# A change to a kernel

A Trainium2 kernel in raw Bass. Each change is traced through the code before it is run; then its result is given, and at the end why.

## The inputs

From the reference program:

~~~python
kernel_name = 'mk_decoder_postln_d2_seqx_r8_fd1e64'
~~~

The reference program's inputs, by name, type and shape:

~~~text
x: float32 [32, 128, 128]
ctx_1024: float32 [32, 128, 128]
L0_attn_Wq: float32 [128, 128]
L0_attn_bq: float32 [128]
L0_attn_Wk: float32 [128, 128]
L0_attn_bk: float32 [128]
L0_attn_Wv: float32 [128, 128]
L0_attn_bv: float32 [128]
L0_attn_Wo: float32 [128, 128]
L0_attn_bo: float32 [128]
L0_attn_orf: float32 [32, 8]
L0_xattn_Wq: float32 [128, 128]
L0_xattn_bq: float32 [128]
L0_xattn_Wk: float32 [128, 128]
L0_xattn_bk: float32 [128]
L0_xattn_Wv: float32 [128, 128]
L0_xattn_bv: float32 [128]
L0_xattn_Wo: float32 [128, 128]
L0_xattn_bo: float32 [128]
L0_ffn_w1_w: float32 [512, 128]
L0_ffn_w1_s: float32 [512]
L0_ffn_w2_w: float32 [512, 128]
L0_ffn_w2_s: float32 [512]
L0_ffn_h1_w: float32 [512, 512]
L0_ffn_h1_s: float32 [512]
L0_ffn_h2_w: float32 [512, 512]
L0_ffn_h2_s: float32 [512]
L0_ffn_w3_w: float32 [128, 512]
L0_ffn_w3_s: float32 [128]
L1_attn_w_q: float32 [16, 8]
L1_attn_b_q: float32 [16, 8]
L1_attn_w_k: float32 [16, 8]
L1_attn_b_k: float32 [16, 8]
L1_attn_v_w: float32 [128, 128]
L1_attn_out_w: float32 [128, 128]
L1_xattn_Wq: float32 [128, 128]
L1_xattn_Wk: float32 [128, 128]
L1_xattn_Wv: float32 [128, 128]
L1_xattn_Wo: float32 [128, 128]
L1_xattn_bo: float32 [128]
L1_ffn_router_w: float32 [8, 128]
L1_ffn_w1: float32 [8, 128, 512]
L1_ffn_w2: float32 [8, 512, 128]
~~~

## The kernel

This version passes the check below. Parts that the changes do not touch are left out, as marked.

~~~python
from contextlib import ExitStack
import concourse.bass as bass
from concourse import mybir
ALU = mybir.AluOpType
ACT = mybir.ActivationFunctionType
F32 = mybir.dt.float32
F32R = mybir.dt.float32r
BF16 = mybir.dt.bfloat16
AX_X = mybir.AxisListType.X
P = 128
NB = 32
H = 16
DK = 8
# ... lines 14 to 18 left out
    def at(self, k):
        return Tile(self.i, self.off + k)
# ... lines 21 to 26 left out
    def buf(self, m):
        return self.off % m
    def lap(self, m):
        return (4 // m) * self.i + self.off // m
def run_slots(eng, slot, first, last, laps=7):
    for t in range(first, 4):
# ... lines 33 to 38 left out
def done(eng, sem, tile, per=1, part=None):
    eng.wait_ge(sem, per * tile.n + (per if part is None else part))
def freed(eng, sem, tile, m, per=1):
    before = tile.at(-m)
    if before.there:
        done(eng, sem, before, per)
# ... lines 45 to 51 left out
def products(pe, out, w_high, w_low, x_high, x_low, start=True, stop=True):
    passes = ((w_high, x_high), (w_high, x_low), (w_low, x_high))
    for k, (w, x) in enumerate(passes):
        mm = pe.matmul(out, w.bitcast(F32R), x.bitcast(F32R), start=start and k == 0, stop=stop and k == 2)
    return mm
class Phase:
# ... lines 58 to 60 left out
    def sb(self, name, shape, dt=F32):
        return self.ctx.enter_context(self.nc.sbuf_tensor(f"{self.name}_{name}", shape, dt))
    def ps(self):
        return self.banks.pop(0)
    def sem(self, name, n=None):
        if n is not None:
            return [self.sem(f"{name}{k}") for k in range(n)]
        self.sems.append(self.nc.alloc_semaphore(f"{self.name}_{name}"))
        return self.sems[-1]
# ... lines 70 to 73 left out
        self.nc.clear_and_free_semaphores(self.sems)
        self.nc.all_engine_barrier()
def softmax_attention(nc, name, banks, x_in, kv_in, x_out, w_qkvo, b_qk, b_vo, ident, head_of_row):
    ph = Phase(nc, name, banks)
# ... lines 78 to 100 stand in the diff
        o_tok = sb("o_tok", [P, 2, P]); oT = sb("oT", [P, 2, P])
        z = sb("z", [P, 2, P]); mark = sb("mark", [P, 1]); stats = sb("stats", [P, 2, 6]); mv = sb("mv", [P, 2, 2])
        vare = sb("vare", [P, 2, 1]); rstd = sb("rstd", [P, 2, 1]); y_t = sb("y", [P, 4, P])
        p_tr = ps()
        p_pj = ps()
        p_mx = [ps(), ps()]
        p_st = [ps(), ps()]
        p_pv = ps()
        p_on = ps()
        first = sem("ident_loaded"); consts = sem("consts_loaded"); ready = sem("consts_ready"); blank = sem("blanks_ready")
        xl, cl, rl = sem("x_loaded", 4), sem("c_loaded", 4), sem("xr_loaded", 2)
# ... lines 112 to 118 stand in the diff
        s_oT = sem("o_transposed"); s_oc = sem("o_copied"); s_y = sem("y_projected")
        s_xb = sem("residual_ready"); s_z = sem("z_ready"); s_bs = sem("stats_ready")
        s_mv = sem("mean_var_ready"); s_ve = sem("var_eps_ready"); s_rs = sem("rstd_ready")
# ... lines 122 to 124 left out
        def _(sp):
            sp.dma_start(idn[:, :], ident).then_inc(first, 16)
# ... lines 127 to 138 left out
                if o.there:
                    done(sp, s_ln, o)
                    sp.dma_start(x_out[o.n], y_t[:, o.buf(4), :]).then_inc(stored[o.buf(4)], 16)
# ... lines 142 to 154 stand in the diff
            pool.wait_ge(consts, n_consts)
            def slot(t):
                n = t.at(-3)
# ... lines 158 to 163 left out
                    pool.tensor_tensor(rstd[:, n.buf(2), :], vare[:, n.buf(2), :], half[:, :],
                                       ALU.pow).then_inc(s_rs, 1)
                k = t.at(2)
# ... lines 167 to 176 stand in the diff
                    freed(pool, s_z, r, 2)
                    pool.tensor_tensor(xb_t[:, r.buf(2), :], xr_t[:, r.buf(2), :], bo_s,
                                       ALU.add).then_inc(s_xb, 1)
            run_slots(pool, slot, -2, NB + 3)
        @block.tensor
        def _(pe):
            pe.wait_ge(first, 16)
            def slot(t):
                a = t.at(2)
# ... lines 186 to 192 stand in the diff
                v = t.at(-1)
                if v.there:
                    done(pe, s_ex, v, 4)
                    freed(pe, s_o1, v, 1)
                    for k in range(4):
                        for c in range(4):
                            h = 4 * c + k
                            mm = pe.matmul(p_pv[32 * c:32 * c + 32, k * P:(k + 1) * P], va[:, v.buf(4), h, :],
                                           probs[:, v.buf(2), h, :], start=True, stop=True)
                    mm.then_inc(s_pv, 1)
# ... lines 203 to 209 stand in the diff
                        done(pe, s_z, t.at(-3))
                    elif a.at(-1).there:
                        done(pe, s_v, a.at(-1))
                        done(pe, s_k, a.at(-1))
                    loaded(pe, cl, a)
                    xT, cT = xT_t[:, a.buf(2), :], c_t[:, a.buf(4), :]
                    pe.matmul(p_pj[:, 0:P], wq_s, xT, start=True, stop=True)
                    pe.matmul(p_pj[:, P:2 * P], wk_s, cT, start=True, stop=True)
# ... lines 218 to 231 stand in the diff
                    rows_scores(0)
                    rows_scores(1)
                o = t.at(-2)
                if o.there:
                    done(pe, s_ot, o)
# ... lines 237 to 248 stand in the diff
                            done(pe, s_ex, t, 4, g - 1)
                        elif t.at(-1).there:
# ... lines 251 to 260 stand in the diff
                if m.there:
                    done(pe, s_mx, m, 4)
                    if o.there:
# ... lines 264 to 270 stand in the diff
                        done(pe, s_v, a)
                        done(pe, s_k, a)
                    else:
                        done(pe, s_z, o.at(-1))
                    pe.matmul(p_pj[:, 0:P], oT[:, o.buf(2), :], wo_s, start=True, stop=True).then_inc(s_y, 1)
                if v.there:
                    done(pe, s_o1, v)
                    freed(pe, s_ot, v, 1)
                    for k in range(4):
                        mm = pe.transpose(p_on[:, k * P:(k + 1) * P], o1[:, v.buf(2), k, :], idn[:, :])
                    mm.then_inc(s_on, 1)
            run_slots(pe, slot, -2, NB + 2)
        @block.scalar
        def _(act):
            act.dma_start(w_s[:, :, :], w_qkvo).then_inc(consts, 16)
            if b_qk is not None:
                act.dma_start(b_s[:, :], b_qk).then_inc(consts, 16)
# ... lines 288 to 294 stand in the diff
                a = t.at(2)
                if a.there:
                    done(act, s_tr, a)
                    freed(act, s_pj, a, 2)
                    act.copy(xT_t[:, a.buf(2), :], p_tr[:, 0:P]).then_inc(s_xc, 1)
                    if a.opens:
                        act.wait_ge(consts, n_consts)
# ... lines 302 to 312 stand in the diff
                        act.copy(kT[:, a.buf(2), :], p_pj[:, P:2 * P]).then_inc(s_k, 1)
                if t.there:
                    freed(act, s_pv, t, 2)
                    for g in range(4):
                        done(act, s_st, t, 4, g + 1)
                        act.activation(probs[:, t.buf(2), 4 * g:4 * g + 4, :], p_st[g % 2][:, :], ACT.Exp,
                                       scale=float(DK) ** -0.5).then_inc(s_ex, 1)
# ... lines 320 to 329 stand in the diff
                    done(dve, s_pv, v)
                    freed(dve, s_on, v, 2)
                    dve.tensor_copy(o1[:, v.buf(2), :, :], p_pv[:, :]).then_inc(s_o1, 1)
                a = t.at(2)
# ... lines 334 to 339 stand in the diff
                        dve.tensor_tensor(va[:, a.buf(4), :, 0:DK], vin,
                                          bv_s.rearrange("p (h d) -> p h d", d=DK), ALU.add).then_inc(s_v, 1)
                    else:
                        dve.tensor_copy(va[:, a.buf(4), :, 0:DK], vin).then_inc(s_v, 1)
# ... lines 344 to 350 stand in the diff
                    freed(dve, s_mt, m, 2)
                    maxima(0)
                    maxima(1)
                n = t.at(-3)
                if n.there:
# ... lines 356 to 358 left out
                    dve.tensor_scalar(y_t[:, n.buf(4), :], z[:, n.buf(2), :], mv[:, n.buf(2), 0:1],
                                      rstd[:, n.buf(2), :], ALU.subtract, ALU.mult).then_inc(s_ln, 1)
                o = t.at(-2)
                if o.there:
                    done(dve, s_oT, o)
                    freed(dve, s_y, o, 2)
                    dve.tensor_copy(oT[:, o.buf(2), :], p_tr[:, 0:P]).then_inc(s_oc, 1)
                if m.there:
                    maxima(2)
# ... lines 368 to 376 stand in the diff
                    freed(dve, s_ln, o, 2)
                    dve.tensor_tensor(z[:, o.buf(2), :], p_pj[:, 0:P], xb_t[:, o.buf(2), :], ALU.add).then_inc(s_z, 1)
                    done(dve, s_z, o)
# ... lines 380 to 384 left out
                if v.there:
# ... lines 386 to 388 left out
                    dve.reciprocal(rden[:, v.buf(2), :, :], on[:, :, :, DK]).then_inc(s_rd, 1)
                    done(dve, s_rd, v)
                    freed(dve, s_oT, v, 2)
                    dve.tensor_tensor(o_tok[:, v.buf(2), :].rearrange("p (c k d) -> p k c d", c=4, k=4),
                                      on[:, :, :, 0:DK],
                                      rden[:, v.buf(2), :, :].unsqueeze(3).broadcast_to([P, 4, 4, DK]),
                                      ALU.mult).then_inc(s_ot, 1)
            run_slots(dve, slot, -2, NB + 3)
def trig_attention(nc, name, banks, x_in, x_out, w_qk, b_qk, quarter, wv, wo, ident, head_of_row16, causal):
# ... lines 398 to 402 left out
    with ph:
        sb, ps, sem = ph.sb, ph.ps, ph.sem
        idn = sb("idn", [P, P])
        hmask = sb("hmask", [P, 8])
# ... lines 407 to 414 left out
        x_t = sb("x", [P, 4, P]); one = sb("one", [P, 8]); x2 = sb("x2", [P, 2, 2, 8, 2, DK]); xr_t = sb("xr", [P, 2, P]); xT = sb("xT", [P, 2, P])
# ... lines 416 to 418 left out
        kd = sb("kd", [P, 2, H, P])
        va = sb("va", [P, 4, H, 32])
        probs = sb("probs", [P, 2, H, P])
# ... lines 422 to 425 left out
        p_tr, p_oT, p_pj = ps(), ps(), ps()
        p_st = [ps(), ps(), ps()]
        p_pv, p_on = ps(), ps()
        first = sem("ident_loaded"); consts = sem("consts_loaded"); ready = sem("consts_ready"); blank = sem("blanks_ready")
# ... lines 430 to 432 left out
        s_sn = sem("sines_ready"); s_kd = sem("kd_ready")
        s_pj = sem("v_projected"); s_v = sem("v_ready")
        s_st = sem("scores"); s_mk = sem("probs_masked"); s_ex = sem("exp_done"); s_pv = sem("pv_done")
# ... lines 436 to 442 left out
        def _(sp):
            sp.dma_start(idn[:, :], ident).then_inc(first, 16)
# ... lines 445 to 460 left out
        def _(pool):
            pool.memset(va[:, :, :, :], 0.0).then_inc(blank, 1)
            pool.wait_ge(blank, 1)
            pool.memset(va[:, :, :, DK:DK + 1], 1.0).then_inc(blank, 1)
            pool.memset(half[:, :], -0.5).then_inc(blank, 1)
            pool.memset(eps[:, :], EPS_LN).then_inc(blank, 1)
            pool.memset(one[:, :], 1.0).then_inc(blank, 1)
            pool.wait_ge(blank, 5)
            def slot(t):
# ... lines 470 to 479 left out
                if a.there:
                    loaded(pool, xl, a)
                    freed(pool, s_tr, a, 2)
                    for f in range(2):
                        pool.tensor_tensor(x2[:, a.buf(2), f],
                                           x_t[:, a.buf(4), 64 * f:64 * f + 64].rearrange("p (h d) -> p h d", d=DK)
                                           .unsqueeze(2).broadcast_to([P, 8, 2, DK]),
                                           one[:, :].unsqueeze(2).unsqueeze(3).broadcast_to([P, 8, 2, DK]),
                                           ALU.mult).then_inc(s_x2, 1)
                k = t.at(1)
                if k.there:
                    if k.opens:
                        pool.wait_ge(consts, n_consts)
                    done(pool, s_sn, k)
                    freed(pool, s_st, k, 2, 4)
                    for f in range(2):
                        pool.tensor_tensor(kd[:, k.buf(2), 8 * f:8 * f + 8, :],
                                           sn[:, k.buf(4), 2 + f, :].unsqueeze(1).broadcast_to([P, 8, P]),
                                           hmask[:, :].unsqueeze(2).broadcast_to([P, 8, P]),
                                           ALU.mult).then_inc(s_kd, 1)
            run_slots(pool, slot, -5, NB + 3, 6)
        @block.tensor
        def _(pe):
            pe.wait_ge(first, 16)
            def slot(t):
                a = t.at(4)
                if a.there:
# ... lines 507 to 510 left out
                    for f in range(2):
                        pe.transpose(p_tr[:, f * P:(f + 1) * P],
                                     x2[:, a.buf(2), f].rearrange("p h c d -> p (h c d)"), idn[:, :])
                    pe.transpose(p_tr[:, 2 * P:3 * P], x_t[:, a.buf(4), :], idn[:, :]).then_inc(s_tr, 1)
                def scores(g):
# ... lines 516 to 519 left out
                    if g >= 2:
                        pe.matmul(p_st[g % 3][:, :], idn_b[:, :], tri4[:, :, :], start=True, stop=False,
                                  skip_group_check=True)
                    for j in range(4):
                        h = 4 * g + j
                        mm = pe.matmul(p_st[g % 3][:, j * P:(j + 1) * P], kd[:, t.buf(2), h, :],
                                       sn[:, t.buf(4), h // 8, :], start=(g < 2), stop=True, skip_group_check=True)
                    mm.then_inc(s_st, 1)
# ... lines 528 to 532 left out
                if o.there:
                    done(pe, s_ot, o)
                    freed(pe, s_oc, o, 1)
                    pe.transpose(p_oT[:, 0:P], o_tok[:, o.buf(2), :], idn[:, :]).then_inc(s_oT, 1)
                w = t.at(3)
                if w.there:
                    if w.opens:
                        pe.wait_ge(consts, n_consts)
                        pe.wait_ge(blank, 5)
                        pe.wait_ge(ready, 8)
# ... lines 543 to 547 left out
                    pe.matmul(p_pj[:, 0:P], xT[:, w.buf(2), :], wv_s[:, :], start=True, stop=True).then_inc(s_pj, 1)
                v = t.at(-1)
                if v.there:
# ... lines 551 to 553 left out
                    for k in range(4):
                        for c in range(4):
                            h = 4 * c + k
                            mm = pe.matmul(p_pv[32 * c:32 * c + 32, k * P:(k + 1) * P], va[:, v.buf(4), h, :],
                                           probs[:, v.buf(2), h, :], start=True, stop=True)
                    mm.then_inc(s_pv, 1)
# ... lines 560 to 562 left out
                if o.there:
# ... lines 564 to 568 left out
                    pe.matmul(p_pj[:, 0:P], oT[:, o.buf(2), :], wo_s[:, :], start=True, stop=True).then_inc(s_y, 1)
                if v.there:
                    done(pe, s_o1, v)
                    freed(pe, s_ot, v, 1)
                    for k in range(4):
                        mm = pe.transpose(p_on[:, k * P:(k + 1) * P], o1[:, v.buf(2), k, :], idn[:, :])
                    mm.then_inc(s_on, 1)
            run_slots(pe, slot, -4, NB + 2, 6)
        @block.scalar
        def _(act):
            for dst, src in ((w_s, w_qk), (b_s, b_qk), (quar, quarter), (tri, causal), (hmask, head_of_row16),
                             (wv_s, wv), (wo_s, wo)):
                act.dma_start(dst[:, :], src).then_inc(consts, 16)
            def slot(t):
                a = t.at(4)
                if a.there:
                    done(act, s_tr, a)
                    freed(act, s_pj, a, 2)
                    act.copy(xT[:, a.buf(2), :], p_tr[:, 2 * P:3 * P]).then_inc(s_xc, 1)
                def exps(g):
                    done(act, s_st, t, 4, g + 1)
                    act.activation(probs[:, t.buf(2), 4 * g:4 * g + 4, :], p_st[g % 3][:, :], ACT.Exp,
                                   scale=float(2 * DK) ** -0.5).then_inc(s_ex, 1)
# ... lines 592 to 596 left out
                if v.there:
                    done(act, s_pv, v)
                    freed(act, s_on, v, 2)
                    act.copy(o1[:, v.buf(2), :, :], p_pv[:, :]).then_inc(s_o1, 1)
# ... lines 601 to 604 left out
                if t.off % 2 == 0 and b.there:
# ... lines 606 to 609 left out
                    first = b.at(-1).buf(4)
# ... lines 611 to 614 left out
        def _(dve):
            dve.wait_ge(consts, n_consts)
            dve.wait_ge(first, 16)
            dve.wait_ge(blank, 5)
            dve.scalar_tensor_tensor(wa[:, :], w_s[:, :], -1.0, w_s[:, :], ALU.mult, ALU.max).then_inc(ready, 1)
            dve.wait_ge(ready, 1)
            dve.tensor_scalar(wa[:, :], wa[:, :], 1.0, None, ALU.add).then_inc(ready, 1)
            dve.wait_ge(ready, 2)
            dve.reciprocal(wr[:, :], wa[:, :]).then_inc(ready, 1)
            dve.wait_ge(ready, 3)
            dve.tensor_scalar(sc[:, :], wr[:, :], 1.0 / STEP, None, ALU.mult).then_inc(ready, 1)
            dve.tensor_scalar(keep[:, :], tri[:, :], 0.0, None, ALU.is_equal).then_inc(ready, 1)
            dve.tensor_copy(idn_b[:, :], idn[:, :]).then_inc(ready, 1)
            dve.tensor_copy(tri4[:, :, :], tri[:, :].unsqueeze(1).broadcast_to([P, 4, P])).then_inc(ready, 1)
            dve.tensor_scalar(bi[:, :], b_s[:, :], 1.0 / STEP, quar[:, :], ALU.mult, ALU.add).then_inc(ready, 1)
            dve.wait_ge(ready, 8)
            def slot(t):
                a = t.at(4)
                if a.there:
# ... lines 634 to 636 left out
                    for f in range(4):
                        dve.tensor_scalar(u[:, a.buf(2), f, :], p_tr[:, (f % 2) * P:(f % 2 + 1) * P], sc[:, f:f + 1],
                                          bi[:, f:f + 1], ALU.mult, ALU.add).then_inc(s_u, 1)
# ... lines 640 to 645 left out
                if w.there:
                    done(dve, s_pj, w)
                    freed(dve, s_pv, w, 4)
                    dve.tensor_copy(va[:, w.buf(4), :, 0:DK],
                                    p_pj[:, 0:P].rearrange("p (h d) -> p h d", d=DK)).then_inc(s_v, 1)
                if t.there:
                    for g in range(2):
                        done(dve, s_ex, t, 4, g + 1)
                        pr = probs[:, t.buf(2), 4 * g:4 * g + 4, :]
                        dve.tensor_tensor(pr, pr, keep[:, :].unsqueeze(1).broadcast_to([P, 4, P]),
                                          ALU.mult).then_inc(s_mk, 1)
                n = t.at(-3)
                if n.there:
# ... lines 659 to 661 left out
                    dve.tensor_scalar(y_t[:, n.buf(4), :], z[:, n.buf(2), :], mv[:, n.buf(2), 0:1],
                                      rstd[:, n.buf(2), :], ALU.subtract, ALU.mult).then_inc(s_ln, 1)
                if o.there:
# ... lines 665 to 667 left out
                    dve.tensor_tensor(z[:, o.buf(2), :], p_pj[:, 0:P], xr_t[:, o.buf(2), :], ALU.add).then_inc(s_z, 1)
# ... lines 669 to 675 left out
                if v.there:
# ... lines 677 to 679 left out
                    dve.reciprocal(rden[:, v.buf(2), :, :], on[:, :, :, DK]).then_inc(s_rd, 1)
                    done(dve, s_rd, v)
                    freed(dve, s_oT, v, 2)
                    dve.tensor_tensor(o_tok[:, v.buf(2), :].rearrange("p (c k d) -> p k c d", c=4, k=4),
                                      on[:, :, :, 0:DK],
                                      rden[:, v.buf(2), :, :].unsqueeze(3).broadcast_to([P, 4, 4, DK]),
                                      ALU.mult).then_inc(s_ot, 1)
                if a.there:
# ... lines 688 to 692 left out
                    dve.tensor_scalar(lap[:, b], nr[:, b], 1.0 / LUT, ROUND, ALU.mult, ALU.add).then_inc(s_lp, 1)
                    done(dve, s_lp, a)
                    dve.tensor_scalar(off[:, b], lap[:, b], ROUND, -float(LUT), ALU.subtract, ALU.mult).then_inc(s_of, 1)
# ... lines 696 to 699 left out
def linear_attention(nc, name, banks, x_in, x_out, w_qkvo, b_qk, b_vo, feat_norm, ident, own_head):
    M = 32
    G = 4
    VW = DK + 1
    root = float(DK) ** -0.25
    ph = Phase(nc, name, banks)
    with ph:
        sb, ps, sem = ph.sb, ph.ps, ph.sem
        idn = sb("idn", [P, P]); own = sb("own", [P, H, VW])
# ... lines 709 to 711 left out
        bq_s, bk_s = b_s[:, 0:1], b_s[:, 1:2]
# ... lines 713 to 723 left out
        qT = sb("qT", [P, 2, P]); qs = sb("qs", [P, 2, P]); kT = sb("kT", [P, 2, P]); ks = sb("ks", [P, 2, P])
# ... lines 725 to 730 left out
        p_tr, p_oT, p_pj, p_y = ps(), ps(), ps(), ps()
        p_zq, p_zk, p_kv, p_on = ps(), ps(), ps(), ps()
        first = sem("ident_loaded"); consts = sem("consts_loaded"); ready = sem("feat_ready"); blank = sem("blanks_ready")
        xl, rl, stored = sem("x_loaded", 4), sem("xr_loaded", 2), sem("y_stored", 4)
        s_tr = sem("x_transposed"); s_xc = sem("x_copied"); s_pj = sem("qkv_projected")
        s_q = sem("q_and_k_ready"); s_v = sem("v_ready"); s_zq = sem("zq_done"); s_zk = sem("zk_done")
# ... lines 737 to 746 left out
        def _(sp):
            sp.dma_start(idn[:, :], ident).then_inc(first, 16)
# ... lines 749 to 764 left out
        def _(pool):
            pool.memset(va[:, :, :, DK:DK + 1], 1.0).then_inc(blank, 1)
            pool.memset(half[:, :], -0.5).then_inc(blank, 1)
# ... lines 768 to 788 left out
        def _(pe):
            pe.wait_ge(first, 16)
            def slot(t):
# ... lines 792 to 796 left out
                if t.there:
                    done(pe, s_ee, t)
                    freed(pe, s_kc, t, 1)
                    for g in range(G):
                        mm = pe.matmul(p_kv[:, 4 * g * VW:4 * (g + 1) * VW], ek[:, t.buf(2), g * P:(g + 1) * P],
# ... lines 802 to 830 left out
                if t.there:
# ... lines 832 to 834 left out
                    for g in range(G):
                        mm = pe.matmul(p_on[:, 4 * g * VW:4 * (g + 1) * VW], eq[:, t.buf(2), g, :],
                                       kvm[:, t.buf(2), 4 * g:4 * g + 4, :], start=True, stop=True)
                    mm.then_inc(s_on, 1)
                if b.there:
                    done(pe, s_q, b, 4)
                    freed(pe, s_eq, b, 1)
                    for g in range(G):
                        out = p_zq[:, g * P:(g + 1) * P]
                        pe.matmul(out, ft[:, g * P:(g + 1) * P], qT[:, b.buf(2), :], start=True, stop=False)
                        mm = pe.matmul(out, nm[:, g * P:(g + 1) * P], qs[:, b.buf(2), :], start=False, stop=True)
# ... lines 846 to 852 left out
        def _(act):
# ... lines 854 to 860 left out
            def slot(t):
                a = t.at(2)
                if a.there:
# ... lines 864 to 872 left out
                    for dst, fn, k, bias, scale in ((qT, ACT.Identity, 0, bq_s, 1.0), (qs, ACT.Square, 0, bqs[:, :], root),
                                                    (kT, ACT.Identity, 1, bk_s, 1.0), (ks, ACT.Square, 1, bks[:, :], root)):
                        act.activation(dst[:, a.buf(2), :], p_pj[:, k * P:(k + 1) * P], fn,
                                       bias=bias, scale=scale).then_inc(s_q, 1)
# ... lines 877 to 988 left out
def feed_forward(nc, name, banks, x_in, x_out, w1, w2, h1, h2, w3, s_hidden, s_out, ident):
    F = 4
    ph = Phase(nc, name, banks)
    with ph:
        sb, ps, sem = ph.sb, ph.ps, ph.sem
        idn = sb("idn", [P, P])
# ... lines 995 to 1014 left out
        consts = sem("gate_loaded"); hidden = sem("hidden_loaded")
        ready = sem("w3_scaled"); blank = sem("blanks_ready")
# ... lines 1017 to 1026 left out
        def rows(a):
# ... lines 1028 to 1070 left out
        def _(pe):
            def transposes(c):
                pe.wait_ge(xl, 16 * (c + 1))
                since(pe, s_xc, c)
                for k in range(CT):
                    mm = pe.transpose(p_tr[:, k * P:(k + 1) * P], x_t[:, k, :], idn[:, :])
# ... lines 1077 to 1086 left out
            def hidden_layer(c, w_l, w_h, a_l, a_h, s_low, s_done, s_read, s_before):
                for m in range(F):
# ... lines 1089 to 1093 left out
                    for k in range(F):
                        if m == 0:
                            pe.wait_ge(s_low, F * c + k + 1)
                        mm = products(pe, p_h[m % 2][:, :], w_h[:, k, cols], w_l[:, k, cols], a_h[:, k, :],
                                      a_l[:, k, :], start=(k == 0), stop=(k == F - 1))
                    mm.then_inc(s_done, 1)
            def output(c):
                since(pe, s_z, c)
                pe.wait_ge(s_a2, F * c + F)
                for j in range(CT):
                    for k in range(F):
                        mm = pe.matmul(p_y[:, j * P:(j + 1) * P], a2[:, k, j * P:(j + 1) * P], w3_o[:, k, :],
                                       start=(k == 0), stop=(k == F - 1))
                mm.then_inc(s_y, 1)
            def slot(c):
                first = isinstance(c, int) and c == 0
# ... lines 1110 to 1129 left out
        def _(act):
# ... lines 1131 to 1156 left out
            act.wait_ge(consts, 64)
# ... lines 1158 to 1160 left out
        def _(dve):
# ... lines 1162 to 1169 left out
            def slot(c):
                if has(c):
                    since(dve, s_m1, F * c)
                    for m in range(F):
                        dve.wait_ge(s_g, F * c + m + 1)
                        dve.wait_ge(s_v, F * c + m + 1)
                        dve.scalar_tensor_tensor(a0[:, m, :], p_v[m % 2][:, :], sh[:, 1, m:m + 1],
                                                 gate[:, m % 2, :], ALU.mult, ALU.mult).then_inc(s_a0, 1)
# ... lines 1178 to 1196 left out
                if has(c - 1):
                    dve.wait_ge(s_rs, c)
                    since(dve, stored, 16 * (c - 1))
                    for j in range(CT):
                        dve.tensor_scalar(y_t[:, j, :], z[:, j, :], mv[:, j, 0:1], rstd[:, j:j + 1],
                                          ALU.subtract, ALU.mult).then_inc(s_ln, 1)
                if has(c + 1):
                    split_x(c + 1)
            dve.wait_ge(consts, 64)
# ... lines 1206 to 1211 left out
            for k in range(F):
                dve.tensor_tensor(w3_o[:, k, :], w3_s[:, k, :], so[:, :], ALU.mult).then_inc(ready, 1)
            run_staggered(dve, slot)
def mixture(nc, name, banks, x_in, x_out, router, w1, w2, ident, before, iota):
    E, TOP_K, F = 8, 2, 4
# ... lines 1217 to 1219 left out
    with ph:
        sb, ps, sem = ph.sb, ph.ps, ph.sem
# ... lines 1222 to 1228 left out
        idn, bef, io, rw = sb("idn", [P, P]), sb("bef", [P, P]), sb("io", [P, E]), sb("rw", [P, E])
# ... lines 1230 to 1235 left out
        consts, xl, s_tr, s_xc = sem("consts"), sem("x_loaded", 2), sem("x_transposed"), sem("x_copied")
        s_xh = sem("x_high_kept")
        s_xa, s_lg, s_lc = sem("x_low_kept"), sem("logits_done"), sem("logits_copied")
        chain = sem("vector_steps"); s_ex = sem("exp_done"); s_cn = sem("counts_done"); blank = sem("blank")
# ... lines 1240 to 1254 left out
        def _(sp):
            for dst, src in ((idn, ident), (bef, before), (io, iota), (rw, router)):
                sp.dma_start(dst[:, :], src).then_inc(consts, 16)
# ... lines 1258 to 1272 left out
        def _(pool):
            pool.memset(ones[:, :], 1.0).then_inc(blank, 1)
            pool.memset(half[:, :], -0.5).then_inc(blank, 1)
            pool.memset(eps[:, :], EPS_LN).then_inc(blank, 1)
            pool.wait_ge(blank, 3)
# ... lines 1278 to 1289 left out
        def _(pe):
            pe.wait_ge(consts, 64)
            pe.wait_ge(blank, 3)
            def routed(c, u, lap):
                if has(c):
                    pe.wait_ge(xl[u], 16 * (lap + 1))
                    since(pe, s_xc, c - 1)
                    for k in range(CT):
                        mm = pe.transpose(p[u][:, k * P:(k + 1) * P], x_t[:, u, k, :], idn[:, :])
                    mm.then_inc(s_tr, 1)
                if has(c - 1):
                    pe.wait_ge(s_xc, c)
                    since(pe, s_lc, c - 1)
                    for k in range(CT):
                        mm = pe.matmul(p[2][:, k * E:(k + 1) * E], xc[:, 1 - u, k, :], rw[:, :], start=True,
                                       stop=True)
                    mm.then_inc(s_lg, 1)
# ... lines 1307 to 1313 left out
            def body(c):
# ... lines 1315 to 1325 left out
                def output(e):
# ... lines 1327 to 1331 left out
                    for j in range(CT):
                        for f in range(F):
                            toks = slice(j * P, (j + 1) * P)
                            mm = pe.matmul(p_y[e % 2][:, toks], hid[:, e % 2, f, toks], w2_s[:, e, f, :],
                                           start=(f == 0), stop=(f == F - 1))
                    mm.then_inc(s_y, 1)
# ... lines 1338 to 1348 left out
        def _(act):
            act.wait_ge(consts, 64)
            act.wait_ge(xl[0], 16)
            act.dma_start(w1_s[:, :, :], w1).then_inc(wl, 16)
            def routed(c, u, lap):
                if has(c):
# ... lines 1355 to 1357 left out
                    act.copy(xc[:, u, :, :], p[u][:, :]).then_inc(s_xc, 1)
            run_paired(act, routed)
            act.wait_ge(wl, 16)
            for e in range(E):
                act.copy(w1_h[:, e, :].bitcast(F32R), w1_s[:, e, :]).then_inc(s_wh, 1)
# ... lines 1363 to 1373 left out
        def _(dve):
# ... lines 1375 to 1393 left out
            dve.wait_ge(consts, 64)
            run_paired(dve, routed)
            dve.wait_ge(s_lc, NC)
            col = io[:, :].unsqueeze(1).broadcast_to([P, NB, E])
# ... lines 1398 to 1402 left out
            tt(v["pr"][:, :, :], v["ex"][:, :, :], wide(r["rs"]), ALU.mult)
            then(dve.tensor_reduce(r["m1"][:, :], v["pr"][:, :, :], AX_X, ALU.max))
            tt(v["eq"][:, :, :], v["pr"][:, :, :], wide(r["m1"]), ALU.is_equal)
            then(dve.scalar_tensor_tensor(v["far"][:, :, :], v["eq"][:, :, :], -float(E), col, ALU.mult, ALU.add))
            then(dve.tensor_reduce(r["i1"][:, :], v["far"][:, :, :], AX_X, ALU.min))
            tt(v["o1"][:, :, :], v["far"][:, :, :], wide(r["i1"]), ALU.is_equal)
            then(dve.scalar_tensor_tensor(v["p2"][:, :, :], v["o1"][:, :, :], -2.0, v["pr"][:, :, :], ALU.mult, ALU.add))
            then(dve.tensor_reduce(r["m2"][:, :], v["p2"][:, :, :], AX_X, ALU.max))
            tt(v["eq2"][:, :, :], v["p2"][:, :, :], wide(r["m2"]), ALU.is_equal)
            then(dve.scalar_tensor_tensor(v["far2"][:, :, :], v["eq2"][:, :, :], -float(E), col, ALU.mult, ALU.add))
            then(dve.tensor_reduce(r["i2"][:, :], v["far2"][:, :, :], AX_X, ALU.min))
            tt(v["o2"][:, :, :], v["far2"][:, :, :], wide(r["i2"]), ALU.is_equal)
            tt(v["wa"][:, :, :], v["o1"][:, :, :], wide(r["m1"]), ALU.mult)
            tt(v["both"][:, :, :], v["o1"][:, :, :], v["o2"][:, :, :], ALU.add)
            assert steps[0] == N_BOTH
            tt(v["wb"][:, :, :], v["o2"][:, :, :], wide(r["m2"]), ALU.mult)
# ... lines 1419 to 1421 left out
            tt(v["gate0"][:, :, :], v["wsum"][:, :, :], wide(r["rd"]), ALU.mult)
# ... lines 1423 to 1433 left out
            tt(gates[:, :, :], v["gate0"][:, :, :], v["keep"][:, :, :], ALU.mult)
            def body(c):
# ... lines 1436 to 1440 left out
                dve.tensor_scalar(acc[:, 1, :, :], xr_t[:, :, :], 2.0, None, ALU.mult).then_inc(s_x2, 1)
                dve.wait_ge(s_gc, c + 1)
                dve.wait_ge(s_x2, c + 1)
                def add(e):
                    dve.wait_ge(s_y, E * c + e + 1)
                    for j in range(CT):
                        if e > 0:
                            dve.wait_ge(s_ac, CT * (E * c + e - 1) + j + 1)
                        dve.scalar_tensor_tensor(acc[:, e % 2, j, :], p_y[e % 2][:, j * P:(j + 1) * P],
                                                 gc[:, j, e:e + 1], acc[:, 1 - e % 2, j, :], ALU.mult,
# ... lines 1451 to 1465 left out
                for j in range(CT):
                    dve.tensor_scalar(y_t[:, j, :], acc[:, 1, j, :], mv[:, j, 0:1], rstd[:, j:j + 1],
                                      ALU.subtract, ALU.mult).then_inc(s_ln, 1)
            run_chunks(dve, body)
def build_decoder(nc, d, out):
# ... lines 1471 to 1476 left out
    softmax_attention(nc, "L0x", banks, keep[0], d["ctx"], keep[1], d["w_qkvo1"], d["b_qk1"],
                      d["b_vo1"], d["ident"], d["head8"])
    feed_forward(nc, "L0f", banks, chunks(keep[1]), chunks(keep[2]), d["w1"], d["w2"], d["h1"], d["h2"], d["w3"],
                 d["s_hidden"], d["s_out"], d["ident"])
    trig_attention(nc, "L1a", banks, keep[2], keep[3], d["w_qk"], d["b_qk"], d["quarter"], d["wv2"], d["wo2"],
                   d["ident"], d["head16"], d["causal"])
    softmax_attention(nc, "L1x", banks, keep[3], d["ctx"], keep[4], d["w_qkvo3"], None,
                      d["b_vo3"], d["ident"], d["head8"])
    mixture(nc, "L1f", banks, chunks(keep[4]), chunks(out), d["router"], d["e1"], d["e2"], d["ident"], d["before"],
            d["experts"])
def lay_out(inp):
    import numpy as np
    a = {k: np.asarray(v) for k, v in inp.items()}
    f32 = np.float32
    M = a["L0_attn_orf"].shape[0]
    E, _, FF = a["L1_ffn_w1"].shape
    F = FF // P
    d = {"x": a["x"], "ctx": a["ctx_1024"].transpose(0, 2, 1)}
    for n, pre in ((0, "L0_attn_"), (1, "L0_xattn_"), (3, "L1_xattn_")):
        d[f"w_qkvo{n}"] = np.stack([a[f"{pre}W{w}"].T for w in "qkvo"], 1)
        if n != 3:
            d[f"b_qk{n}"] = np.stack([a[f"{pre}bq"], a[f"{pre}bk"]], 1)
            d[f"b_vo{n}"] = np.stack([a[f"{pre}bv"], a[f"{pre}bo"]])
        else:
            d[f"b_vo{n}"] = a[f"{pre}bo"]
    feat, norm = np.zeros((H, DK, H, M), f32), np.zeros((H, DK, H, M), f32)
    for h in range(H):
        feat[h, :, h, :] = a["L0_attn_orf"].T
        norm[h, :, h, :] = -0.5
    d["feat_norm"] = np.stack([feat.reshape(P, H * M), norm.reshape(P, H * M)], 1)
    own = np.zeros((4, M, 4, 4, DK + 1), f32)
    for j in range(4):
        own[j, :, :, j, :] = 1.0
    d["own_head"] = own.reshape(P, H, DK + 1)
# ... lines 1511 to 1514 left out
    d["s_hidden"] = np.stack([a[f"L0_ffn_{n}_s"].reshape(F, P).T for n in ("w1", "w2", "h1", "h2")], 1)
    d["s_out"] = a["L0_ffn_w3_s"]
    def rows(w):
        return np.broadcast_to(w.reshape(2, 8, 1, DK), (2, 8, 2, DK)).reshape(2, P).T
    for n in "wb":
        d[f"{n}_qk"] = np.concatenate([rows(a[f"L1_attn_{n}_q"]), rows(a[f"L1_attn_{n}_k"])], 1)
    quarter = np.zeros((8, 2, DK), f32)
# ... lines 1522 to 1525 left out
    d["e1"] = a["L1_ffn_w1"].transpose(1, 0, 2)
    d["e2"] = a["L1_ffn_w2"].reshape(E, F, P, P).transpose(2, 0, 1, 3)
    row, col = np.arange(P)[:, None], np.arange(P)[None, :]
# ... lines 1529 to 1535 stand in the diff
def kernel(**inputs):
    import concourse.bacc as bacc
    from concourse.bass_utils import run_bass_kernel_spmd
# ... lines 1539 to 1546 left out
~~~

## The check

Each version is built for the chip and then run in the instruction-level simulator with its race detector on. The run must end, and the outputs must be finite and agree with the reference within bounds. A version can fail by a data race, a semaphore race, a deadlock, NaN or inf, wrong values, a read of memory that it has not written, or a refusal by the build. The simulator fills memory that was never written with NaN and refuses most reads of bytes that still belong to an earlier tile. The race detector takes semaphore waits and drains, with what follows from them, as order. Queue order serves between TensorE's matmuls and transposes, except in the row-tile case below; on another engine it does not order a compute instruction's write after an earlier compute instruction's read, whatever the distance. It also counts as data races, when nothing orders them, two engines on one PSUM bank and 32-partition quadrant, reads included; two matmuls from different row tiles of one tiling mode into one bank and quadrant; and two Pool instructions in which different Q7 cores both read or both write the same 16 partitions, the cores being counted from each operand's start partition. A wait on an engine's compute instruction covers its earlier compute instructions. Most reads of SBUF or PSUM bytes last written under another tensor's name are refused, padding included.

## Change 1, to the kernel above

~~~diff
--- before.py
+++ after.py
@@ -78,23 +78,22 @@
     with ph:
         sb, ps, sem = ph.sb, ph.ps, ph.sem
         idn = sb("idn", [P, P])
-        hmask = sb("hmask", [P, H])
+        hrows = sb("hrows", [P, 2, H])
+        hmask = hrows[:, 0, :]
         w_s = sb("w", [P, 4, P])
         wq_s, wk_s, wv_s, wo_s = (w_s[:, k, :] for k in range(4))
         b_s = sb("b", [P, 2])
         bq_s, bk_s = b_s[:, 0:1], b_s[:, 1:2]
         bvo_s = sb("bvo", [P, 2, P])
         bv_s, bo_s = bvo_s[:, 0, :], bvo_s[:, 1, :]
-        pick = sb("pick", [P, H, P], BF16)
         warm = sb("warm", [P, 1]); half, eps = sb("half", [P, 1]), sb("eps", [P, 1])
         x_t = sb("x", [P, 4, P]); c_t = sb("c", [P, 4, P])
         xr_t = sb("xr", [P, 2, P]); xb_t = sb("xb", [P, 2, P])
         xT_t = sb("xT", [P, 2, P])
-        qT = sb("qT", [P, 4, P]); kT = sb("kT", [P, 2, P])
+        qa = sb("qa", [P, 4, P]); qb = sb("qb", [P, 4, P]); kT = sb("kT", [P, 2, P])
         kd = sb("kd", [P, 4, H, P])
         va = sb("va", [P, 4, H, 32])
-        nmax = sb("nmax", [P, 2, P])
-        nmaxT = sb("nmaxT", [P, 2, P], BF16)
+        nmax = sb("nmax", [P, 2, H, 8])
         probs = sb("probs", [P, 2, H, P])
         o1 = sb("o1", [P, 2, 4, P])
         rden = sb("rden", [P, 2, 4, 4])
@@ -112,7 +111,7 @@
         stored = sem("y_stored", 4)
         s_tr = sem("x_transposed"); s_xc = sem("x_copied")
         s_pj = sem("qkv_projected"); s_q = sem("q_ready"); s_k = sem("k_ready"); s_v = sem("v_ready")
-        s_kd = sem("kd_ready"); s_sq = sem("scores_q"); s_mx = sem("max_ready")
+        s_kd = sem("kd_ready"); s_zr = sem("q_zeroed"); s_sq = sem("scores_q"); s_mx = sem("max_ready")
         s_mt = sem("max_transposed"); s_mc = sem("max_copied")
         s_st = sem("scores_k"); s_ex = sem("exp_done"); s_pv = sem("pv_done"); s_o1 = sem("pv_copied")
         s_on = sem("pv_transposed"); s_rd = sem("reciprocals_ready"); s_ot = sem("o_normalised")
@@ -142,13 +141,14 @@
             run_slots(sp, slot, -4, NB + 3)
             for k in range(4):
                 sp.wait_ge(stored[k], 16 * NB // 4)
+        halves = ((slice(0, 64), slice(0, 8)), (slice(64, P), slice(8, H)))
         n_consts = 16 * (4 if b_qk is not None else 3)
         @block.gpsimd
         def _(pool):
             pool.memset(va[:, :, :, :], 0.0).then_inc(blank, 1)
             pool.wait_ge(blank, 1)
             pool.memset(va[:, :, :, DK:DK + 1], 1.0).then_inc(blank, 1)
-            pool.memset(nmax[:, :, :], 0.0).then_inc(blank, 1)
+            pool.memset(nmax[:, :, :, :], 0.0).then_inc(blank, 1)
             pool.memset(half[:, :], -0.5).then_inc(blank, 1)
             pool.memset(eps[:, :], EPS_LN).then_inc(blank, 1)
             pool.wait_ge(blank, 5)
@@ -167,10 +167,12 @@
                 if k.there:
                     done(pool, s_k, k)
                     freed(pool, s_st, k, 4, 4)
-                    pool.tensor_tensor(kd[:, k.buf(4), :, :],
-                                       kT[:, k.buf(2), :].unsqueeze(1).broadcast_to([P, H, P]),
-                                       hmask[:, :].unsqueeze(2).broadcast_to([P, H, P]),
-                                       ALU.mult).then_inc(s_kd, 1)
+                    for half_no, (rows, heads) in enumerate(halves):
+                        pool.tensor_tensor(kd[rows, k.buf(4), heads, :],
+                                           kT[rows, k.buf(2), :].unsqueeze(1).broadcast_to([P // 2, 8, P]),
+                                           hmask[rows, heads].unsqueeze(2).broadcast_to([P // 2, 8, P]),
+                                           ALU.mult).then_inc(s_kd, 1)
+                        done(pool, s_kd, k, 2, half_no + 1)
                 r = t.at(-1)
                 if r.there:
                     loaded(pool, rl, r)
@@ -186,7 +188,7 @@
                 if a.there:
                     loaded(pe, xl, a)
                     if t.there:
-                        done(pe, s_mc, t)
+                        done(pe, s_mc, t, 2)
                     elif a.at(-1).there:
                         done(pe, s_xc, a.at(-1))
                     pe.transpose(p_tr[:, 0:P], x_t[:, a.buf(4), :], idn[:, :]).then_inc(s_tr, 1)
@@ -203,7 +205,7 @@
                 if a.there:
                     if a.opens:
                         pe.wait_ge(consts, n_consts)
-                        pe.wait_ge(ready, 1)
+                        pe.wait_ge(ready, 8)
                         pe.wait_ge(blank, 5)
                     done(pe, s_xc, a)
                     if t.at(-3).there:
@@ -218,14 +220,15 @@
                     pe.matmul(p_pj[:, 2 * P:3 * P], cT, wv_s, start=True, stop=True).then_inc(s_pj, 1)
                 m = t.at(1)
                 if m.there:
-                    done(pe, s_kd, m)
-                    done(pe, s_q, m)
+                    done(pe, s_kd, m, 2)
+                    done(pe, s_q, m, 2)
+                    done(pe, s_zr, m, 2)
                 def rows_scores(g):
                     if g >= 2:
                         done(pe, s_mx, m, 4, g - 1)
                     elif m.at(-1).there:
                         done(pe, s_mx, m.at(-1), 4, g + 3)
-                    q_hi = qT[:, m.buf(4), :].bitcast(BF16)[:, 1:2 * P:2]
+                    q_hi = (qa if g < 2 else qb)[:, m.buf(4), :].bitcast(BF16)[:, 1:2 * P:2]
                     k_hi = kd[:, m.buf(4), 4 * g:4 * g + 4, :].bitcast(BF16)[:, :, 1:2 * P:2]
                     pe.matmul(p_mx[g % 2][:, :], q_hi, k_hi, start=True, stop=True).then_inc(s_sq, 1)
                 if m.there:
@@ -237,12 +240,12 @@
                     if a.there:
                         done(pe, s_xc, a)
                     elif t.there:
-                        done(pe, s_mc, t)
+                        done(pe, s_mc, t, 2)
                     else:
                         done(pe, s_oc, o.at(-1))
                     pe.transpose(p_tr[:, 0:P], o_tok[:, o.buf(2), :], idn[:, :]).then_inc(s_oT, 1)
                 if t.there:
-                    done(pe, s_mc, t)
+                    done(pe, s_mc, t, 2)
                 for g in range(4):
                     if t.there:
                         if g >= 2:
@@ -251,10 +254,8 @@
                             done(pe, s_ex, t.at(-1), 4, g + 3)
                         for j in range(4):
                             out = p_st[g % 2][:, j * P:(j + 1) * P]
-                            pe.matmul(out, kd[:, t.buf(4), 4 * g + j, :], qT[:, t.buf(4), :],
-                                      start=(j == 0), stop=False, skip_group_check=True)
-                            mm = pe.matmul(out, pick[:, 4 * g + j, :], nmaxT[:, t.buf(2), :],
-                                           start=False, stop=True, skip_group_check=True)
+                            mm = pe.matmul(out, kd[:, t.buf(4), 4 * g + j, :],
+                                           (qa if g < 2 else qb)[:, t.buf(4), :], start=True, stop=True)
                         mm.then_inc(s_st, 1)
                     if m.there and g in (1, 2):
                         rows_scores(g + 1)
@@ -264,7 +265,7 @@
                         done(pe, s_oc, o)
                     elif a.there:
                         done(pe, s_xc, a)
-                    pe.transpose(p_tr[:, 0:P], nmax[:, m.buf(2), :], idn[:, :]).then_inc(s_mt, 1)
+                    pe.transpose(p_tr[:, 0:P], nmax[:, m.buf(2), :, :].rearrange("p s e -> p (s e)"), idn[:, :]).then_inc(s_mt, 1)
                 if o.there:
                     done(pe, s_oc, o)
                     if a.there:
@@ -288,7 +289,7 @@
                 act.dma_start(bvo_s[:, :, :], b_vo.partition_broadcast(P)).then_inc(consts, 16)
             else:
                 act.dma_start(bo_s, b_vo.partition_broadcast(P)).then_inc(consts, 16)
-            act.dma_start(hmask[:, :], head_of_row).then_inc(consts, 16)
+            act.dma_start(hrows[:, :, :], head_of_row).then_inc(consts, 16)
             act.wait_ge(blank, 5)
             act.activation(warm[:, :], half[:, :], ACT.Exp)
             def slot(t):
@@ -302,11 +303,13 @@
                     done(act, s_pj, a)
                     if a.at(-4).there:
                         done(act, s_st, a.at(-4), 4)
-                    if b_qk is not None:
-                        act.activation(qT[:, a.buf(4), :], p_pj[:, 0:P], ACT.Identity, bias=bq_s).then_inc(s_q, 1)
-                    else:
-                        act.copy(qT[:, a.buf(4), :], p_pj[:, 0:P]).then_inc(s_q, 1)
-                    freed(act, s_kd, a, 2)
+                    for q, (rows, heads) in zip((qa, qb), halves):
+                        if b_qk is not None:
+                            act.activation(q[rows, a.buf(4), :], p_pj[rows, 0:P], ACT.Identity,
+                                           bias=bq_s[rows, :]).then_inc(s_q, 1)
+                        else:
+                            act.copy(q[rows, a.buf(4), :], p_pj[rows, 0:P]).then_inc(s_q, 1)
+                    freed(act, s_kd, a, 2, 2)
                     if b_qk is not None:
                         act.activation(kT[:, a.buf(2), :], p_pj[:, P:2 * P], ACT.Identity, bias=bk_s).then_inc(s_k, 1)
                     else:
@@ -320,10 +323,12 @@
             run_slots(act, slot, -2, NB)
         @block.vector
         def _(dve):
-            dve.wait_ge(first, 16)
-            dve.tensor_copy(pick[:, :, :], idn[:, 0:H].unsqueeze(2).broadcast_to([P, H, P])).then_inc(ready, 1)
+            dve.wait_ge(blank, 5)
             dve.wait_ge(consts, n_consts)
-            dve.wait_ge(blank, 5)
+            for b in range(4):
+                for rows, heads in ((halves[1][0], halves[0][1]), (halves[0][0], halves[1][1])):
+                    dve.tensor_copy(kd[rows, b, heads, :], hrows[rows, 1, heads].unsqueeze(2)
+                                    .broadcast_to([P // 2, 8, P])).then_inc(ready, 1)
             def slot(t):
                 v = t.at(-1)
                 if v.there:
@@ -334,6 +339,9 @@
                 if a.there:
                     done(dve, s_pj, a)
                     done(dve, s_k, a)
+                    freed(dve, s_st, a, 4, 4)
+                    dve.memset(qa[64:P, a.buf(4), :], 0.0).then_inc(s_zr, 1)
+                    dve.memset(qb[0:64, a.buf(4), :], 0.0).then_inc(s_zr, 1)
                     freed(dve, s_pv, a, 4)
                     vin = p_pj[:, 2 * P:3 * P].rearrange("p (h d) -> p h d", d=DK)
                     if b_qk is not None:
@@ -344,7 +352,7 @@
                 m = t.at(1)
                 def maxima(g):
                     done(dve, s_sq, m, 4, g + 1)
-                    dve.tensor_reduce(nmax[:, m.buf(2), 4 * g:4 * g + 4],
+                    dve.tensor_reduce(nmax[:, m.buf(2), (8 + 4 * g) % H:(8 + 4 * g) % H + 4, 0],
                                       p_mx[g % 2][:, :].rearrange("p (h k) -> p h k", k=P), AX_X, ALU.max,
                                       negate=True).then_inc(s_mx, 1)
                 if m.there:
@@ -368,9 +376,8 @@
                     maxima(3)
                 if m.there:
                     done(dve, s_mt, m)
-                    if m.at(-2).there:
-                        done(dve, s_st, m.at(-2), 4)
-                    dve.tensor_copy(nmaxT[:, m.buf(2), :], p_tr[:, 0:P]).then_inc(s_mc, 1)
+                    dve.tensor_copy(qa[64:P, m.buf(4), :], p_tr[64:P, 0:P]).then_inc(s_mc, 1)
+                    dve.tensor_copy(qb[0:64, m.buf(4), :], p_tr[0:64, 0:P]).then_inc(s_mc, 1)
                 if o.there:
                     done(dve, s_y, o)
                     done(dve, s_xb, o)
@@ -1529,7 +1536,8 @@
     d["ident"] = (row == col).astype(f32)
     d["causal"] = np.where(row > col, f32(-30000), f32(0))
     d["before"] = (row < col).astype(f32)
-    d["head8"] = (row // DK == np.arange(H)[None, :]).astype(f32)
+    of_head, of_max = row // DK == np.arange(H)[None, :], row == DK * ((np.arange(H)[None, :] + 8) % H)
+    d["head8"] = np.stack([of_head, of_max], 1).astype(f32)
     d["head16"] = (row // (2 * DK) == np.arange(8)[None, :]).astype(f32)
     d["experts"] = np.broadcast_to(np.arange(E, dtype=f32), (P, E))
     return {k: np.ascontiguousarray(v) for k, v in d.items()}
~~~

### Trace

1. The hunks, in order.
- Buffers: `hmask` becomes slice 0 of `hrows` [P,2,H]; `pick` and `nmaxT` go; `qT` becomes `qa` and `qb`; `nmax` becomes [P,2,H,8].
- Semaphore `s_zr` is added.
- `halves` is added: rows 0:64 with heads 0:8, rows 64:128 with heads 8:16. The Pool memset of `nmax` gains a dimension.
- Pool writes `kd` in two halves, two `s_kd` per tile, with a wait after each.
- PE: `s_mc` waits count 2 per tile, `ready` becomes 8, and `s_kd`, `s_q`, `s_zr` count 2.
- `rows_scores` picks `qa` or `qb`; the score matmuls lose the `pick` matmul and all take `start=True`; the max transpose reads `nmax` flattened.
- ScalarE: DMA of `hrows`; two q writes of 64 rows; `s_kd` freed at 2 per tile.
- VectorE: eight constant copies into `kd`; two memsets per tile; maxima at stride 8; two copies out of `p_tr`.
- Host: `head8` becomes [P,2,H].

2. Space. `pick` (4096 bytes) and `nmaxT` (512) leave. A second q buffer (2048) and 64 bytes of `hrows` arrive, and `nmax` stays at 1024. The total shrinks, so no sum is needed.

3. Do the maxima land on the right rows? `(8 + 4 * g) % H` gives slots 8, 12, 0, 4 for g = 0..3, so head h sits in slot (h+8)%16, element 0. Flattened, that is column 8*((h+8)%16). The transpose makes it row 64..120 for h < 8 and row 0..56 for h >= 8. `of_max` is `row == DK * ((h + 8) % H)`, the same row. Head 0 gives row 64, head 7 row 120, head 8 row 0, head 15 row 56. VectorE copies rows 64:128 to `qa` and 0:64 to `qb`, matching `qa if g < 2 else qb`. The indices agree.

4. Is the product the same? For head 3, `kd` rows 0:64 hold kT masked to rows 24:32. Rows 64:128 hold `hrows[rows, 1, heads]`, one only at row 88, for every key column. `qa` holds q in rows 0:64 and the negated maxima above. The matmul gives k.q plus -max of that query, on [key, query]. The rows-scores output has queries on partitions, because `q_hi` is stationary, so `nmax` is per query and its transpose has queries as columns. This equals the old sum, with the maximum now in fp32.

5. Does the maxima pass see stale maxima or NaN in the other half? It contracts all 128 rows, and the constant one in `kd` meets `qa[64:P]`. That half must be zero then. `dve.memset(qa[64:P, ...], 0.0)` and the `qb[0:64]` memset each increment `s_zr`, and PE waits `done(pe, s_zr, m, 2)`, 2 for tile 0 and 64 for tile 31. The high 16 bits of fp32 zero are bf16 zero. Other `nmax` columns were zeroed by Pool and stay zero, since the reduce writes element 0 only. PE and VectorE both wait `blank` 5, which is still five increments: two on `va`, then `nmax`, `half`, `eps`. No NaN path.

6. Can the memset hit a buffer still read? Tile 4 uses buffer 0. `freed(dve, s_st, a, 4, 4)` waits for 4*0+4 = 4, all score matmuls of tile 0. Its rows-scores came earlier on PE and are covered. The tile 0 copy of maxima into the same bytes, on VectorE, was waited by PE through `s_mc` before those matmuls, so write after write is ordered as well. For tile 31 the wait is 4*27+4 = 112. ScalarE's q write waits the same `s_st`, and its partitions are disjoint from the memset's.

7. Maxima copy over the zeros: the wait on `s_st` of `m.at(-2)` was removed. Which reads precede it? The rows-scores of m read the zeros. PE issues `s_mt` of m after `rows_scores(3)` (it waits all four `s_mx`, which come from those scores), and VectorE does `done(dve, s_mt, m)`. The old tile m-4 is covered by step 6. The removed wait guarded the two-slot `nmaxT`, which is gone.

8. `p_tr` bank. PE's next writes wait `done(pe, s_mc, t, 2)`: 2 after tile 0, so both copies have read. All three wait places changed, at the x transpose, the o transpose and before the scores. The two copies use rows 64:128 and 0:64 with equal input and output starts. VectorE reading PSUM and writing fp32 SBUF is legal.

9. `p_pj`. ScalarE reads it in three instructions, the last incrementing `s_k`. VectorE and PE wait `s_k`, which covers the earlier reads. Bias `bq_s[rows, :]` starts on the output's partition. `s_q` becomes 2 per tile, as PE waits.

10. Pool halves. Cores are counted from the operand start, so core 0 serves partitions 64:80 in the second half, where a full-width instruction uses core 4. The Trainium skill's GPSIMD page says consecutive Pool instructions are no barrier between cores. Is anything shared? `kd`, `kT` and `hrows` are touched only by the halves, always with the same cores per partition. The `done(pool, s_kd, k, 2, half_no + 1)` waits (1 then 2 for tile 0, 63 then 64 for tile 31) also order each half with its neighbours, `rstd` before and `xb_t` after. Shapes are [64,8,128] on every operand.

11. `kT` reuse: `freed(act, s_kd, a, 2, 2)` for tile 2 waits 2, both halves of tile 0. `kd` reuse: `freed(pool, s_st, k, 4, 4)` is unchanged.

12. Constant parts of `kd`. VectorE writes rows 64:128 of heads 0:8 and rows 0:64 of heads 8:16, for 4 buffers, 8 increments of `ready`. Pool never writes those quarters, so they persist. PE waits `ready` 8 at `a.opens`, before any score. Their source `hrows` has landed by `dve.wait_ge(consts, n_consts)`; the number of constant DMAs stays 4 or 3. VectorE no longer waits `first`, and its only read of `idn` was the removed copy.

13. PSUM flags. Each of the four score matmuls of a bank now has `start=True`. The PSUM page says the flag clears bits, not data, and that harm comes to a group still open. These are single matmuls on disjoint 128-column ranges, so nothing accumulates afterwards.

14. Deadlock? VectorE in slot t newly waits `s_st` of tile t-2, issued in PE slot t-2. That needed `s_mc` of t-2, from VectorE slot t-3, and exps of ScalarE up to t-2. All come earlier. PE needs `s_zr` of t+1 in slot t, and VectorE issues it in slot t-1. Pool's own waits are on its own finished instructions. No cycle.

15. Host. `row` is [P,1], so both arrays are [P,16] and the stack on axis 1 gives [P,2,16], the shape of `hrows`. The table is built identically for both calls, and the `b_qk is None` call uses `act.copy` with the same counts.

16. Forecast: a pass. The riskiest new access is the reuse of the idle half of `qa`/`qb` for zeros and then maxima. It is closed by `freed(dve, s_st, a, 4, 4)`, `done(pe, s_zr, m, 2)` and `done(dve, s_mt, m)`. What remains is an unseen line waiting on a semaphore whose rate changed, or a builder rule.

Verdict before the run: it passes the check (chance of passing: 90 in 100).

### Result

The version passed the check.

## Why change 1 passed

A near version failed with a data race:

~~~text
RaceCondition: Serialization hazard (Pool instruction with Q7 core 0 reading SBUF partitions 64-79 then Pool instruction with Q7 core 4 reading SBUF partitions 64-79): the earlier instruction is Pool instruction #118 and engine Pool is only synchronized with Pool instructions through #114 when the current instruction issues; two Q7 cores both reading, or both writing, the same 16 SBUF partitions at the same time can corrupt data and hang the Pool engine (seen on trn2 hardware). Make the Pool engine wait for the earlier instruction's completion before it issues the current one.
Earlier instruction:
[cut]
~~~

From that version to this one:

~~~diff
--- before.py
+++ after.py
@@ -168,9 +168,10 @@
                     done(pool, s_k, k)
                     freed(pool, s_st, k, 4, 4)
-                    for rows, heads in halves:
+                    for half_no, (rows, heads) in enumerate(halves):
                         pool.tensor_tensor(kd[rows, k.buf(4), heads, :],
                                            kT[rows, k.buf(2), :].unsqueeze(1).broadcast_to([P // 2, 8, P]),
                                            hmask[rows, heads].unsqueeze(2).broadcast_to([P // 2, 8, P]),
                                            ALU.mult).then_inc(s_kd, 1)
+                        done(pool, s_kd, k, 2, half_no + 1)
                 r = t.at(-1)
                 if r.there:
~~~

The easiest place to break was Pool's split of `kd`. The second half starts at partition 64. By the rule in the message and the check, its Q7 cores count from there, so core 0 reads partitions 64-79. A full-width `pool.tensor_tensor` starts at 0 and gives those partitions to core 4. Two cores reading the same 16 partitions unordered is a hazard whichever tensors are named.

The near version had the same two halves without `done(pool, s_kd, k, 2, half_no + 1)`. Its message gives core 0, then core 4, both reading 64-79, with Pool synchronised only through #114 while the earlier instruction was #118. The earlier one is likely a second half. The later one is likely the `xb_t` addition, the first full-width Pool operation to follow a second half in the printed slots.

The added wait after the second half orders it before that addition. The wait after the first half covers earlier full-width instructions, such as the previous `xb_t` addition or the `rstd` power, before the second half starts.

The reused halves of `qa` and `qb` hold through `freed(dve, s_st, a, 4, 4)`, `done(pe, s_zr, m, 2)` and `done(dve, s_mt, m)`. The maxima reach the rows that `of_max` marks.

The trace in hindsight. The forecast was right. Step 10 decided it: it counted cores from the operand's start, found core 0 against core 4 on partitions 64:80, and closed this with the added wait (1 then 2 for tile 0, 63 then 64 for tile 31, recounted). It named both neighbours, `rstd` and `xb_t`. Its question about shared tensors was secondary, since the message goes by partitions. One clause of step 10 goes too far: it says the waits order each half with its neighbours, `rstd` before included, but no printed wait between the `rstd` power and the first half covers that power. That is harmless, because the first half starts at partition 0 and uses the same cores as a full-width instruction. Step 12 rested partly on left-out VectorE lines for other reads of `idn`. The pass settles for the simulator step 16's doubts about an unseen wait at an old rate and a builder rule; a chip run is not run.

To carry over. When a Pool instruction is split so that one part starts at a nonzero partition, count the Q7 cores from each operand's start and check for a completion wait between that part and the full-width Pool instructions before and after it, even if they touch other tensors.
